# Conv block: group norms, iterated attention bases, depthwise and pointwise convolutions

A Trainium2 kernel in raw Bass, and a series of changes to it. Each change is traced through the code, then its result is given.

Each batch is group-normalised, split into fp16 high and low halves, run through three attention stages, rebuilt, normalised again, and passed through a depthwise and a pointwise convolution with pruning masks. Every engine runs its own instruction stream, and a batch body is looped B - 1 times and then run once more as the last. The eight PSUM banks are reused under several names: `lg_ps`, `dw_ps` and `mm_ps` for logits, depthwise and reconstruction, `tr_ps` for transposes, `up_ps` for the update, `pw_ps` for pointwise tiles, and bank 7 for statistics. All order between engines comes from semaphores, counted per batch by `nth` outside the setup. The tensor, scalar, vector and Pool engines start on the next batch during the pointwise loop, where `stat_a`, `spread_a`, `hi_a`, `turn_block` and `take_block` for batch b + 1 are interleaved.

## The inputs

The reference program's inputs, by name, type and shape:

~~~text
x: float32 [16, 512, 64, 64]
L0_conv_bases: float32 [1, 512, 64]
L1_conv_dw_w: float32 [512, 1, 3, 3]
L1_conv_dw_b: float32 [512]
L1_conv_bn1_g: float32 [512]
L1_conv_bn1_b: float32 [512]
L1_conv_bn1_m: float32 [512]
L1_conv_bn1_v: float32 [512]
L1_conv_pw_w: float32 [512, 512, 1, 1]
L1_conv_pw_b: float32 [512]
L1_conv_bn2_g: float32 [512]
L1_conv_bn2_b: float32 [512]
L1_conv_bn2_m: float32 [512]
L1_conv_bn2_v: float32 [512]
~~~

## The kernel

This version passes the check below. Parts that the changes do not touch are left out, as marked.

~~~python
from contextlib import ExitStack
import numpy as np
import concourse.bass as bass
from concourse import mybir
F32 = mybir.dt.float32
F16 = mybir.dt.float16
ALU = mybir.AluOpType
ACT = mybir.ActivationFunctionType
AX = mybir.AxisListType
P = 128
GROUP = 16
STAGES = 3
EPS_NORM = 1e-6
EPS_GN = 1e-5
EPS_BN = 1e-5
DW_THRESH = 4.0
PW_THRESH = 0.001
BASE_SCALE = 2.0 ** 10
ATTN_SCALE = 2.0 ** 14
PW_SCALE = 2.0 ** 6
PE_TAPS = 4
ROWS = 16
MM = 512
def below(x):
    return float(np.nextafter(np.float32(x), np.float32(0.0)))
def conv_preact_block(
    nc, x, bases, dw_w, dw_b, bn1_g, bn1_b, bn1_m, bn1_v, pw_w, pw_b, bn2_g, bn2_b, bn2_m, bn2_v, out,
):
    B, C, HH, WW = x.shape
    K = bases.shape[2]
    N = HH * WW
    T = C // P
    NT = N // P
    GRP = MM // K
    NG = NT // GRP
    NC = N // MM
    NR = HH // ROWS
    CH = ROWS * WW
    LOP = N // 4
    PW = WW + 2
    DVE_TAPS = 9 - PE_TAPS
    INV_N = 1.0 / N
    BLOCKS = [(i % 2, i // 2) for i in range(NT // 2)] + [(t, i) for t in (2, 3) for i in range(NT // 4)]
    EARLY = NT // 2
    EV_OWNER = ['v' if e in (0, 1, 3, 5, 8, 9, 12, 13, 15, 16, 18, 20, 23, 25, 27, 29, 31) else 'a' for e in range(NT)]
    AHEAD = NC - 1
    EV_DVE = EV_OWNER.count('v')
    EV_NTH = [EV_OWNER[:e + 1].count(EV_OWNER[e]) for e in range(NT)]
    assert C == 512 and K == 64 and CH == 2 * MM and T == 4
    xv = x.rearrange("b (t p) h w -> b t p (h w)", p=P)
    ov = out.rearrange("b (t p) h w -> b t p (h w)", p=P)
    w_dram = nc.dram_tensor("pw_split", [P, T * 2 * C], F16, kind="Internal").ap()
    with ExitStack() as ctx:
        def sb(name, shape, dt):
            return ctx.enter_context(nc.sbuf_tensor(name, shape, dt))
        step_of = {}
        def sem(name, per, unit=1):
            s = ctx.enter_context(nc.semaphore(name))
            step_of[s] = (per, unit)
            return s
        def nth(s, batch, k):
            per, unit = step_of[s]
            return batch * (per * unit) + k * unit
# ... lines 64 to 117 left out
        c2 = sb("c2", [P, T], F32)
        banks = ctx.enter_context(nc.psum_tensor("banks", [P, 8, MM], F32))
        lg_ps = [banks[:, g, :].rearrange("p (i k) -> p i k", k=K) for g in range(4)]
        dw_ps = [banks[:, 2 * i:2 * i + 2, :].rearrange("p a (h w) -> p (a h) w", w=WW) for i in range(3)]
        mm_ps = [banks[:, i, :] for i in range(6)]
        up_ps = banks[:, 6, :]
        rc_ps = banks[:, 6, :]
        up_t = banks[:, 6, 0:T * K].rearrange("p (t k) -> p t k", k=K)
        tr_ps = [banks[:, 4 + i, :].bitcast(F16) for i in range(3)]
        pw_ps = [banks[:, i, :] for i in (2, 3, 0, 1)]
        sum_ps = banks[:, 7, 0:1]
        st_ps = banks[:, 7, 0:2]
        sd_ps = banks[:, 7, 2:3]
        prm_in = sem("prm_in", 1, 16)
        w_in = sem("w_in", 1, 16)
        bas_in = sem("bas_in", 1, 16)
        const_ok = sem("const_ok", 1)
        setup_p = sem("setup_p", 1)
        setup_v = sem("setup_v", 1)
# ... lines 137 to 139 left out
        gate = ctx.enter_context(nc.semaphore("gate"))
# ... lines 141 to 213 left out
        SETUP_V = 13 + 4 * T
        def place_T(e):
            t, i = BLOCKS[e]
            return featT[:, 4 * i:4 * i + 4, :, t * P:(t + 1) * P]
        block = ctx.enter_context(nc.Block())
        @block.sync
        def _(sp):
            def load_x(batch, t):
                if t >= 2:
                    sp.wait_ge(a_lov, nth(a_lov, batch, t - 1))
                    sp.wait_ge(a_lop, nth(a_lop, batch, t - 1))
                sp.dma_start(x_st[t], xv[bass.ds(batch, 1), t].rearrange("a p n -> (a p) n")).then_inc(
                    x_in[t], 16)
# ... lines 227 to 256 left out
            sp.wait_ge(setup_v, SETUP_V)
            sp.dma_start(w_dram, w16[:].rearrange("p t s c -> p (t s c)")).then_inc(w_saved, 16)
            sp.wait_ge(setup_t, 2 + T)
            for t in range(T):
                load_x(0, t)
# ... lines 262 to 267 left out
        def _(pool):
            def lo_a(batch, t):
                pool.wait_ge(a_hi, nth(a_hi, batch, 2 * t + 2))
                pool.tensor_tensor(halves[t][:, 1, 0:LOP], x_st[t][:, 0:LOP],
                                   halves[t][:, 0, 0:LOP], ALU.subtract).then_inc(a_lop, 1)
            def pow_a(batch, t):
                pool.wait_ge(a_var, nth(a_var, batch, t + 1))
                pool.tensor_tensor(s_a, var_a, mhalf_c, ALU.pow).then_inc(a_pow, 1)
            def body(b, last):
                for s in range(STAGES):
                    for g in range(NG):
                        n = s * NG + g
                        pool.wait_ge(ahi_ok, nth(ahi_ok, b, n + 1))
                        pool.tensor_tensor(a_hl[:, g * GRP:(g + 1) * GRP, 1, :], attn[g % 2],
                                                     a_hl[:, g * GRP:(g + 1) * GRP, 0, :], ALU.subtract).then_inc(alo_ok, 1)
                    pool.wait_ge(n2_ok, nth(n2_ok, b, s + 1))
                    pool.tensor_tensor(rt, n2, half_c, ALU.pow).then_inc(rt_ok, 1)
                pool.wait_ge(a_lov, nth(a_lov, b, T))
                pool.sem_inc(gate, 1)
                pool.memset(pad[:], 0.0).then_inc(brd_ok, 1)
                def pow_c(t):
                    pool.wait_ge(c_var, nth(c_var, b, t + 1))
                    pool.tensor_tensor(s_c[t], var_c[t], mhalf_c, ALU.pow).then_inc(c_pow, 1)
                pow_c(0)
                pow_c(1)
                for t in range(T):
                    for j in range(NR):
                        n = t * NR + j
                        if j == 3 and t + 2 < T:
                            pow_c(t + 2)
                        pool.wait_ge(hhi_ok, nth(hhi_ok, b, n + 1))
                        pool.tensor_tensor(hid[:, 2 * j:2 * j + 2, t, 1, :], h32[n % 2],
                                                     hid[:, 2 * j:2 * j + 2, t, 0, :], ALU.subtract).then_inc(hlo_ok, 1)
                if not last:
                    pow_a(b + 1, 0)
                    for t in range(1, T):
                        pow_a(b + 1, t)
                        lo_a(b + 1, t - 1)
                    lo_a(b + 1, T - 1)
            pool.memset(ident[:], 0.0)
            pool.memset(ident16[:], 0.0)
            pool.memset(fold[:], 0.0)
# ... lines 310 to 315 left out
            pool.memset(half_c, 0.5)
            pool.memset(mhalf_c, -0.5).then_inc(setup_p, 1)
            pool.wait_ge(setup_p, 1)
            pool.affine_select(out=ident[:], in_=ident[:], compare_op=ALU.not_equal, fill=1.0, base=0,
                               pattern=[[-1, P]], channel_multiplier=1)
# ... lines 321 to 328 left out
            pool.affine_select(out=gv, in_=gv, compare_op=ALU.is_ge, fill=0.0, base=0,
                               pattern=[[-GROUP, P // GROUP], [0, GROUP]], channel_multiplier=1).then_inc(setup_p, 1)
            pool.wait_ge(setup_p, 2)
            pool.affine_select(out=fv, in_=fv, compare_op=ALU.not_equal, fill=1.0, base=-K,
                               pattern=[[0, 2], [-1, K]], channel_multiplier=1)
            pool.affine_select(out=gv, in_=gv, compare_op=ALU.is_ge, fill=0.0, base=GROUP - 1,
                               pattern=[[GROUP, P // GROUP], [0, GROUP]], channel_multiplier=-1).then_inc(const_ok, 1)
            pool.wait_ge(setup_v, 3)
            pool.tensor_tensor(prm[:, V1, :], prm[:, V1, :], mhalf_c.to_broadcast([P, T]), ALU.pow)
            pool.tensor_tensor(prm[:, V2, :], prm[:, V2, :], mhalf_c.to_broadcast([P, T]), ALU.pow).then_inc(setup_p, 1)
            pool.wait_ge(setup_v, 11)
            pool.tensor_tensor(work[:, 1, 0:K], work[:, 1, 0:K], half_c.to_broadcast([P, K]), ALU.pow).then_inc(setup_p, 1)
            for t in range(T):
                pow_a(0, t)
                lo_a(0, t)
            with pool.Fori(0, B - 1) as b:
                body(b, False)
            body(B - 1, True)
        @block.scalar
        def _(act):
            def hi_a(batch, t, h, b_free):
                act.wait_ge(a_norm, nth(a_norm, batch, t + 1))
                if b_free is not None and t < T - 1:
                    act.wait_ge(y_out[t], nth(y_out[t], b_free, 1))
                if t == T - 1:
                    act.wait_ge(a_lov, nth(a_lov, batch, t))
                    act.wait_ge(a_lop, nth(a_lop, batch, t))
                px = slice(h * N // 2, (h + 1) * N // 2)
                act.activation(halves[t][:, 0, px], x_st[t][:, px], ACT.Identity).then_inc(a_hi, 1)
            def squares(b, t):
                act.wait_ge(c_nmg, nth(c_nmg, b, t + 1))
                act.activation(pix32[:, :, t, :], feat[:, t, :].rearrange("p (j m) -> p j m", m=MM),
                               ACT.Square, bias=nmg[t], accum_out=sq[t]).then_inc(c_sq, 1)
            def image(b, t, j):
                if j == 0:
                    act.wait_ge(c_nb, nth(c_nb, b, t + 1))
                    if t == 0:
                        act.wait_ge(brd_ok, nth(brd_ok, b, 1))
                if t > 0:
                    act.wait_ge(tap_ok, nth(tap_ok, b, ((t - 1) * NR + min(j + 2, NR)) * DVE_TAPS))
                act.activation(img[:, 1 + j * ROWS:1 + (j + 1) * ROWS, 1:1 + WW],
                                         feat[:, t, j * CH:(j + 1) * CH].rearrange("p (h w) -> p h w", w=WW),
                                         ACT.Identity, bias=nb_c[t], scale=s_c[t]).then_inc(img_ok, 1)
            def diagonals(b, t):
                if t > 1:
                    act.wait_ge(dwp_ok, nth(dwp_ok, b, (t - 1) * NR))
                for k in range(PE_TAPS):
                    ins = act.activation(diag[:, t % 2, k, :], ident[:], ACT.Identity, scale=taps[:, t, k:k + 1])
                ins.then_inc(diag_ok, 1)
            def hidden(b, t, j):
                n = t * NR + j
                if t + 1 < T and j > 0:
                    image(b, t + 1, j - 1)
                act.wait_ge(tap_ok, nth(tap_ok, b, (n + 1) * DVE_TAPS))
                if n >= 2:
                    act.wait_ge(hlo_ok, nth(hlo_ok, b, n - 1))
                hv = h32[n % 2].rearrange("p a (h w) -> p (a h) w", w=WW)
                act.activation(hv, dw_ps[n % 3], ACT.Relu, bias=c1[:, t:t + 1]).then_inc(h32_ok, 1)
                if t + 1 < T and j == NR - 1:
                    image(b, t + 1, j)
                act.wait_ge(h32_ok, nth(h32_ok, b, n + 1))
                if t >= 2 and j == 0:
                    act.wait_ge(hmax_ok, nth(hmax_ok, b, t - 1))
                act.activation(hid[:, 2 * j:2 * j + 2, t, 1, :], h32[n % 2], ACT.Relu, bias=dwt_c,
                               accum_out=hov[t % 2][:, j:j + 1]).then_inc(hov_ok, 1)
                act.activation(hid[:, 2 * j:2 * j + 2, t, 0, :], h32[n % 2], ACT.Identity).then_inc(hhi_ok, 1)
            def result(b, u, j):
                n = u * NC + j
                act.wait_ge(pw_ok, nth(pw_ok, b, n + 1))
                if u > 0 and j % (NC // 2) == 0:
                    act.wait_ge(y_ok, nth(y_ok, b, 2 * u - 1 + j // (NC // 2)))
                act.activation(res[:, j * MM:(j + 1) * MM], pw_ps[n % 4], ACT.Relu,
                                       bias=c2[:, u:u + 1], scale=i2[:, u:u + 1]).then_inc(r_ok, 1)
            def over(b, u, j):
                n = u * NC + j
                act.wait_ge(r_ok, nth(r_ok, b, n + 1))
                if n >= 4:
                    act.wait_ge(rov_ok, nth(rov_ok, b, n - 3))
                else:
                    act.wait_ge(hlo_ok, nth(hlo_ok, b, T * NR - 1 + n // 2))
                if u >= 2 and j == 0:
                    act.wait_ge(rmax_ok, nth(rmax_ok, b, u - 1))
                act.activation(work[:, n % 4, :], res[:, j * MM:(j + 1) * MM], ACT.Relu, bias=pwt_c,
                               accum_out=rov[u % 2][:, j:j + 1]).then_inc(rov_ok, 1)
            def take_block(b, e):
                act.wait_ge(trx_ok, nth(trx_ok, b, e + 1))
                act.activation(place_T(e),
                               tr_ps[e % 3].rearrange("p (i s c) -> p i s c", s=2, c=P),
                               ACT.Identity).then_inc(eva_ok, 1)
            def body(b, last):
                def exponentials(s, g):
                    n = s * NG + g
                    act.wait_ge(sub_ok, nth(sub_ok, b, n + 1))
                    act.activation(logit[g % 2], logit[g % 2], ACT.Exp, scale=1.0 / BASE_SCALE).then_inc(exp_ok, 1)
                def high(s, g):
                    n = s * NG + g
                    act.wait_ge(att_ok, nth(att_ok, b, n + 1))
                    if g == 0 and s > 0:
                        act.wait_ge(up_ok, nth(up_ok, b, s))
                    act.activation(a_hl[:, g * GRP:(g + 1) * GRP, 0, :], attn[g % 2],
                                   ACT.Identity).then_inc(ahi_ok, 1)
# ... lines 430 to 477 left out
                for u in range(T):
                    for j in range(NC):
                        if not last and u == T - 1:
                            for e in (2 * j - 4, 2 * j - 3):
                                if e >= 0 and EV_OWNER[e] == 'a':
                                    take_block(b + 1, e)
                        result(b, u, j)
                        if j > 0:
                            over(b, u, j - 1)
                        if j == NC - 1:
                            over(b, u, j)
                        for k, at in enumerate(((1, 4), (1, 5), (2, 4), (2, 5), (3, 3), (3, 4), (3, 5), (3, 6))):
                            if not last and (u, j) == at:
                                hi_a(b + 1, k // 2, k % 2, b)
                if not last:
                    for e in range(EARLY - 4, EARLY):
                        if EV_OWNER[e] == 'a':
                            take_block(b + 1, e)
            for t in range(T):
                for h in range(1):
                    act.wait_ge(setup_t, 3 + t)
                    act.activation(w16[:, t, 0, :], banks[:, t, :], ACT.Identity).then_inc(setup_a, 1)
            for t in range(T):
                hi_a(0, t, 0, None)
                hi_a(0, t, 1, None)
            for e in range(EARLY):
                if EV_OWNER[e] == 'a':
                    take_block(0, e)
            with act.Fori(0, B - 1) as b:
                body(b, False)
            body(B - 1, True)
        @block.vector
        def _(dve):
            def stats_a(batch, t):
                dve.wait_ge(x_in[t], nth(x_in[t], batch, 1))
                for j in range(NC):
                    ins = dve.bn_stats(bn_s[:, j, :], x_st[t][:, j * MM:(j + 1) * MM])
                ins.then_inc(bns_ok, 1)
                dve.wait_ge(bns_ok, nth(bns_ok, batch, t + 1))
                dve.sem_inc(gate, 1)
                dve.bn_aggr(mv, bn_s[:].rearrange("p j s -> p (j s)")).then_inc(a_stat, 1)
            def spread_a(batch, t):
                dve.wait_ge(a_gm, nth(a_gm, batch, t + 1))
                dve.tensor_copy(gm, st_ps).then_inc(gmc_ok, 1)
                dve.wait_ge(gmc_ok, nth(gmc_ok, batch, t + 1))
                dve.tensor_tensor(dev, mv[:, 0:1], gm[:, 0:1], ALU.subtract).then_inc(dif_ok, 1)
                dve.wait_ge(dif_ok, nth(dif_ok, batch, t + 1))
                dve.tensor_tensor(dev, dev, dev, ALU.mult).then_inc(a_dev, 1)
            def scale_a(batch, t):
                dve.wait_ge(a_gv, nth(a_gv, batch, t + 1))
                dve.tensor_scalar(var_a, sd_ps, gm[:, 1:2], EPS_GN, ALU.add, ALU.add).then_inc(a_var, 1)
                dve.wait_ge(a_pow, nth(a_pow, batch, t + 1))
                dve.scalar_tensor_tensor(nb_a, gm[:, 0:1], -1.0, s_a, ALU.mult, ALU.mult).then_inc(a_nb, 1)
                dve.wait_ge(a_nb, nth(a_nb, batch, t + 1))
                dve.tensor_scalar(x_st[t], x_st[t], s_a, nb_a, ALU.mult, ALU.add).then_inc(a_norm, 1)
            def low_a(batch, t):
                dve.wait_ge(a_hi, nth(a_hi, batch, 2 * t + 2))
                dve.tensor_tensor(halves[t][:, 1, LOP:N], x_st[t][:, LOP:N],
                                  halves[t][:, 0, LOP:N], ALU.subtract).then_inc(a_lov, 1)
            def take_block(b, e):
                dve.wait_ge(trx_ok, nth(trx_ok, b, e + 1))
                dve.tensor_copy(place_T(e),
                                tr_ps[e % 3].rearrange("p (i s c) -> p i s c", s=2, c=P)).then_inc(evv_ok, 1)
            def softmax(b, n, g):
                dve.wait_ge(lg_ok, nth(lg_ok, b, n + 1))
                if n > 0:
                    dve.wait_ge(sub_ok, nth(sub_ok, b, n))
                dve.tensor_reduce(mx, lg_ps[g], AX.X, ALU.max).then_inc(max_ok, 1)
                dve.wait_ge(max_ok, nth(max_ok, b, n + 1))
                dve.tensor_tensor(logit[g % 2], lg_ps[g],
                                            mx.unsqueeze(2).to_broadcast([P, GRP, K]), ALU.subtract).then_inc(sub_ok, 1)
            def normalise(b, n, g):
                dve.wait_ge(exp_ok, nth(exp_ok, b, n + 1))
                if n > 0:
                    dve.wait_ge(att_ok, nth(att_ok, b, n))
                dve.tensor_reduce(sm, logit[g % 2], AX.X, ALU.add).then_inc(sm_ok, 1)
                dve.wait_ge(sm_ok, nth(sm_ok, b, n + 1))
                dve.reciprocal(ri, sm).then_inc(ri_ok, 1)
                dve.wait_ge(ri_ok, nth(ri_ok, b, n + 1))
                if n >= 2:
                    dve.wait_ge(alo_ok, nth(alo_ok, b, n - 1))
                    dve.wait_ge(asum_ok, nth(asum_ok, b, n - 1))
                dve.scalar_tensor_tensor(attn[g % 2], logit[g % 2], ATTN_SCALE,
                                                   ri.unsqueeze(2).to_broadcast([P, GRP, K]), ALU.mult, ALU.mult).then_inc(att_ok, 1)
            def total(b, n, g):
                dve.wait_ge(att_ok, nth(att_ok, b, n + 1))
                dve.tensor_reduce(asum[:, g, :], attn[g % 2].rearrange("p i k -> p k i"), AX.X,
                                  ALU.add).then_inc(asum_ok, 1)
            def rebase(b, s):
                dve.wait_ge(ssum_ok, nth(ssum_ok, b, s + 1))
                dve.tensor_scalar(den, sum_ps, EPS_NORM * ATTN_SCALE, EPS_NORM, ALU.add, ALU.mult).then_inc(den_ok, 1)
                dve.wait_ge(den_ok, nth(den_ok, b, 3 * s + 1))
                dve.wait_ge(rt_ok, nth(rt_ok, b, s + 1))
# ... lines 571 to 573 left out
                dve.wait_ge(den_ok, nth(den_ok, b, 3 * s + 3))
                dve.tensor_scalar(base, up_ps, den, BASE_SCALE, ALU.mult, ALU.mult).then_inc(base_ok, 1)
                if s < STAGES - 1:
                    dve.wait_ge(bhi_ok, nth(bhi_ok, b, s + 1))
                    dve.tensor_tensor(b_hl[:, :, 1, :], up_t, b_hl[:, :, 0, :], ALU.subtract).then_inc(blo_ok, 1)
                else:
                    dve.wait_ge(bhi_ok, nth(bhi_ok, b, s + 1))
                    dve.tensor_tensor(bT[:, 1, :], base, bT[:, 0, :], ALU.subtract).then_inc(blo_ok, 1)
            def add_x(b, t, j):
                if j % 2 == 0:
                    dve.wait_ge(xr_in[j // 2], nth(xr_in[j // 2], b, t + 1))
                dve.wait_ge(rec_ok, nth(rec_ok, b, t * NC + j + 1))
                dve.scalar_tensor_tensor(
                    feat[:, t, j * MM:(j + 1) * MM], mm_ps[(t * NC + j) % 6] if t < 2 else rc_ps,
                    1.0 / (BASE_SCALE * ATTN_SCALE), stage[:, j * MM:(j + 1) * MM], ALU.mult, ALU.add,
                    accum_out=sums[t][:, j:j + 1]).then_inc(x1_ok, 1)
            def sum_c(b, t):
                dve.wait_ge(x1_ok, nth(x1_ok, b, (t + 1) * NC))
                dve.tensor_reduce(sm1[t], sums[t], AX.X, ALU.add).then_inc(c_sum, 1)
            def mean_c(b, t):
                dve.wait_ge(c_gm, nth(c_gm, b, t + 1))
                dve.tensor_scalar(nmg[t], st_ps[:, 0:1], -INV_N, None, ALU.mult).then_inc(c_nmg, 1)
            def var_c_(b, t):
                dve.wait_ge(c_gv, nth(c_gv, b, t + 1))
                dve.tensor_scalar(var_c[t], sd_ps, INV_N, EPS_GN, ALU.mult, ALU.add).then_inc(c_var, 1)
            def bias_c(b, t):
                dve.wait_ge(c_pow, nth(c_pow, b, t + 1))
                dve.tensor_tensor(nb_c[t], nmg[t], s_c[t], ALU.mult).then_inc(c_nb, 1)
# ... lines 602 to 622 left out
            def prune(b, t):
                dve.wait_ge(hov_ok, nth(hov_ok, b, (t + 1) * NR))
                dve.tensor_reduce(hm1, hov[t % 2], AX.X, ALU.add).then_inc(hmax_ok, 1)
                dve.wait_ge(hmax_ok, nth(hmax_ok, b, t + 1))
                dve.tensor_scalar(mask1[:, t:t + 1], hm1, 0.0, None, ALU.is_gt).then_inc(mask1_ok, 1)
                dve.wait_ge(mask1_ok, nth(mask1_ok, b, t + 1))
                if t == 0:
                    dve.wait_ge(wl_in, nth(wl_in, b, 1))
                dve.tensor_scalar(w16[:, t], w16[:, t], mask1[:, t:t + 1], None, ALU.mult).then_inc(w_ok, 1)
            def finish(b, u):
                dve.wait_ge(rov_ok, nth(rov_ok, b, (u + 1) * NC))
                dve.tensor_reduce(rm1, rov[u % 2], AX.X, ALU.add).then_inc(rmax_ok, 1)
                dve.wait_ge(rmax_ok, nth(rmax_ok, b, u + 1))
                dve.tensor_scalar(mask2, rm1, 0.0, None, ALU.is_gt).then_inc(mask2_ok, 1)
                dve.wait_ge(mask2_ok, nth(mask2_ok, b, u + 1))
                for h in range(2):
                    px = slice(h * N // 2, (h + 1) * N // 2)
                    dve.scalar_tensor_tensor(feat[:, u, px], res[:, px], mask2, feat[:, u, px],
                                             ALU.mult, ALU.add).then_inc(y_ok, 1)
            def body(b, last):
                softmax(b, 0, 0)
                normalise(b, 0, 0)
                take_block(b, 23)
                total(b, 0, 0)
                take_block(b, 25)
                softmax(b, 1, 1)
                take_block(b, 27)
                normalise(b, 1, 1)
                take_block(b, 29)
                total(b, 1, 1)
                softmax(b, 2, 2)
                take_block(b, 31)
                for s in range(STAGES):
                    for g in range(3 if s == 0 else 0, NG + 1):
                        if g < NG:
                            softmax(b, s * NG + g, g)
                        if g >= 1:
                            normalise(b, s * NG + g - 1, g - 1)
                            total(b, s * NG + g - 1, g - 1)
                    if s == STAGES - 1:
                        for g in range(2):
# ... lines 664 to 689 left out
                else:
# ... lines 691 to 709 left out
                    take_block(nb, 5)
                    spread_a(nb, 3)
                    scale_a(nb, 3)
                    take_block(nb, 8)
                    take_block(nb, 9)
                    low_a(nb, 2)
                    take_block(nb, 12)
                    take_block(nb, 13)
                    take_block(nb, 15)
                    low_a(nb, 3)
                    finish(b, 3)
                    for e in (16, 18, 20):
                        take_block(nb, e)
            n = [0]
            def step(ins):
                n[0] += 1
                ins.then_inc(setup_v, 1)
                dve.wait_ge(setup_v, n[0])
            dve.wait_ge(setup_t, 1)
            step(dve.tensor_copy(prm[:], banks[:, 7, 0:10 * T].rearrange("p (i t) -> p i t", t=T)))
            step(dve.tensor_scalar(prm[:, V1, :], prm[:, V1, :], EPS_BN, None, ALU.add))
            step(dve.tensor_scalar(prm[:, V2, :], prm[:, V2, :], EPS_BN, None, ALU.add))
            dve.wait_ge(setup_p, 3)
            step(dve.tensor_tensor(prm[:, G1, :], prm[:, G1, :], prm[:, V1, :], ALU.mult))
            step(dve.tensor_tensor(prm[:, G2, :], prm[:, G2, :], prm[:, V2, :], ALU.mult))
# ... lines 735 to 739 left out
            step(dve.tensor_tensor(work[:, 2, 0:T * K], work[:, 0, 0:T * K], work[:, 0, 0:T * K], ALU.mult))
            dve.wait_ge(setup_t, 2)
            step(dve.tensor_copy(work[:, 1, 0:K], up_ps[:, 0:K]))
            dve.wait_ge(setup_p, 4)
            step(dve.tensor_scalar(work[:, 1, 0:K], work[:, 1, 0:K], EPS_NORM, None, ALU.add))
            step(dve.reciprocal(work[:, 1, 0:K], work[:, 1, 0:K]))
# ... lines 746 to 769 left out
        def _(pe):
            mm = nc.tensor.matmul
            def stat_a(batch, t):
                pe.wait_ge(a_stat, nth(a_stat, batch, t + 1))
                mm(st_ps, gavg[:], mv, start=True, stop=True).then_inc(a_gm, 1)
            def spread_a(batch, t):
                pe.wait_ge(a_dev, nth(a_dev, batch, t + 1))
                mm(sd_ps, gavg[:], dev, start=True, stop=True).then_inc(a_gv, 1)
            def logits(bh, g, tiles):
                for i in range(GRP):
                    nt = g * GRP + i
                    px = slice(nt * P, (nt + 1) * P)
                    for t in tiles:
                        for fs, bs in ((0, 0), (0, 1), (1, 0)):
                            ins = mm(lg_ps[g][:, i, :], halves[t][:, fs, px], bh[:, t, bs, :],
                                     start=(i == 0 and t == 0 and fs + bs == 0),
                                     stop=(t == T - 1 and fs == 1), skip_group_check=True)
                return ins
            def turn_block(b, e):
                if e >= 3:
                    own, ev = (evv_ok, EV_NTH[e - 3]) if EV_OWNER[e - 3] == 'v' else (eva_ok, EV_NTH[e - 3])
                    pe.wait_ge(own, nth(own, b, ev))
                pe.sem_inc(gate, 1)
                t, blk = BLOCKS[e]
                out_v = tr_ps[e % 3].rearrange("p (i s c) -> p i s c", s=2, c=P)
                for i in range(4):
                    for fs in range(2):
                        px = slice((4 * blk + i) * P, (4 * blk + i + 1) * P)
                        ins = nc.tensor.transpose(out_v[:, i, fs, :], halves[t][:, fs, px], ident16[:])
                ins.then_inc(trx_ok, 1)
            def turn_attn(b, g):
                pe.wait_ge(alo_ok, nth(alo_ok, b, (STAGES - 1) * NG + g + 1))
                if g >= 2:
                    pe.wait_ge(aTv_ok, nth(aTv_ok, b, g - 1))
                pe.sem_inc(gate, 1)
                for i in range(GRP):
                    ins = nc.tensor.transpose(tr_ps[g % 2][:, i * P:(i + 1) * P],
                                              a_hl[:, g * GRP + i].rearrange("p s k -> p (s k)"), ident16[:])
                ins.then_inc(tra_ok, 1)
            def update(b, s, g):
                for i in range(GRP):
                    nt = g * GRP + i
                    first, end = nt == 0, nt == NT - 1
                    mm(up_ps, a_hl[:, nt].rearrange("p s k -> p (s k)"), featT[:, nt, 0, :],
                       start=first, stop=False, skip_group_check=True)
                    ins = mm(up_ps[0:K], a_hl[:, nt, 0, :], featT[:, nt, 1, :],
                             start=False, stop=end, skip_group_check=True)
                return ins
            def recon(b, c):
                t, j = c // NC, c % NC
                o = mm_ps[c % 6] if t < 2 else rc_ps
                if t >= 2:
                    pe.wait_ge(x1_ok, nth(x1_ok, b, c))
                elif c >= 6:
                    pe.wait_ge(x1_ok, nth(x1_ok, b, c - 5))
                mm(o, bT[:, 0, t * P:(t + 1) * P], aT[:, 4 * j:4 * j + 4, :], start=True, stop=False)
                mm(o, bT[0:K, 1, t * P:(t + 1) * P], aT[0:K, 4 * j:4 * j + 4, :],
                   start=False, stop=True).then_inc(rec_ok, 1)
            def depthwise(b, n):
# ... lines 829 to 833 left out
                if n >= 3:
                    pe.wait_ge(h32_ok, nth(h32_ok, b, n - 2))
                for h in range(2):
                    c = 2 * NC + NC // 2 + 2 * (n - 1) + h
                    if n > 0 and c < T * NC:
                        recon(b, c)
                    pe.wait_ge(img_ok, nth(img_ok, b, t * NR + min(j + 1 + h, NR)))
                    o = banks[:, 2 * (n % 3) + h, :].rearrange("p (h w) -> p h w", w=WW)
                    for k in range(PE_TAPS):
# ... lines 843 to 845 left out
                        if n == 0 and k % 2 == 0:
                            recon(b, 2 * NC + 2 * h + k // 2)
                ins.then_inc(dwp_ok, 1)
            def pointwise(b, u, j, tiles):
                n = u * NC + j
                for t in tiles:
                    if t == 0 and n >= 4:
                        pe.wait_ge(r_ok, nth(r_ok, b, n - 3))
                    elif t == 0:
                        pe.wait_ge(h32_ok, nth(h32_ok, b, T * NR - 2 + n // 2 * 2))
                    if t == T - 1 and u == 0:
                        pe.wait_ge(hlo_ok, nth(hlo_ok, b, t * NR + j // 2 + 1))
                    if n == 0:
                        pe.wait_ge(w_ok, nth(w_ok, b, t + 1))
                    for ws, hs in ((0, 0), (0, 1), (1, 0)):
                        ins = mm(pw_ps[n % 4], w16[:, t, ws, u * P:(u + 1) * P], hid[:, j, t, hs, :],
                                 start=(t == 0 and ws + hs == 0), stop=(t == T - 1 and ws == 1))
                if tiles[-1] == T - 1:
                    ins.then_inc(pw_ok, 1)
            def body(b, last):
                for s in range(STAGES):
                    if s == 0:
                        for g in range(NG):
                            logits(b0_hl, g, [0])
                        for g in range(NG):
# ... lines 871 to 874 left out
                            logits(b0_hl, g, [2])
                        for e in range(EARLY, EARLY + 5):
                            turn_block(b, e)
                        pe.wait_ge(a_lov, nth(a_lov, b, T))
                        pe.wait_ge(a_lop, nth(a_lop, b, T))
                        for g in range(NG):
                            logits(b0_hl, g, [T - 1]).then_inc(lg_ok, 1)
                        for e in range(EARLY + 5, NT):
                            turn_block(b, e)
                        pe.wait_ge(evv_ok, nth(evv_ok, b, EV_DVE))
                        pe.wait_ge(eva_ok, nth(eva_ok, b, NT - EV_DVE))
                    else:
                        pe.wait_ge(blo_ok, nth(blo_ok, b, s))
                        for g in range(NG):
                            logits(b_hl, g, range(T)).then_inc(lg_ok, 1)
                    for g in range(NG):
                        pe.wait_ge(alo_ok, nth(alo_ok, b, s * NG + g + 1))
                        ins = update(b, s, g)
                    ins.then_inc(up_ok, 1)
                    if s == STAGES - 1:
                        turn_attn(b, 0)
                        turn_attn(b, 1)
                    pe.wait_ge(asum_ok, nth(asum_ok, b, (s + 1) * NG))
                    for half in range(2):
                        for g in range(NG):
                            ins = mm(sum_ps[half * K:(half + 1) * K], asum[:, g, :], one_c,
                                     start=(g == 0), stop=(g == NG - 1))
                    ins.then_inc(ssum_ok, 1)
                    pe.wait_ge(upc_ok, nth(upc_ok, b, s + 1))
                    mm(up_ps, fold[:], upd, start=True, stop=True).then_inc(fold_ok, 1)
                    if s == STAGES - 1:
                        for g in range(2, NG):
                            turn_attn(b, g)
                    if s < STAGES - 1:
# ... lines 909 to 911 left out
                        for t in range(T):
                            ins = nc.tensor.transpose(up_t[:, t, :], base[0:K, t * P:(t + 1) * P], ident[0:K, 0:K])
                        ins.then_inc(bt_ok, 1)
                pe.wait_ge(blo_ok, nth(blo_ok, b, STAGES))
                pe.wait_ge(aTv_ok, nth(aTv_ok, b, 2))
                pe.wait_ge(aTa_ok, nth(aTa_ok, b, 2))
                def mean_c(t):
                    pe.wait_ge(c_sum, nth(c_sum, b, t + 1))
                    if t > 0:
                        pe.wait_ge(c_var, nth(c_var, b, t))
                    mm(st_ps[:, 0:1], gavg[:], sm1[t], start=True, stop=True).then_inc(c_gm, 1)
                def var_c_(t):
                    pe.wait_ge(c_sq, nth(c_sq, b, t + 1))
                    mm(sd_ps, gavg[:], sq[t], start=True, stop=True).then_inc(c_gv, 1)
                for c in range(NC):
                    recon(b, c)
                mean_c(0)
                for c in range(NC, 2 * NC):
                    if c == NC + AHEAD:
                        var_c_(0)
                    recon(b, c)
                mean_c(1)
                for n in range(T * NR):
                    if n % NR == 1 and n < 3 * NR:
                        var_c_(1 + n // NR)
                    if n % NR == 3 and n < NC:
                        mean_c(2 + n // NR)
                    depthwise(b, n)
                for j in range(4):
                    pointwise(b, 0, j, range(T - 1))
                for u in range(T):
                    for j in range(NC):
                        pointwise(b, u, j, [T - 1] if u * NC + j < 4 else range(T))
                        if last:
                            continue
                        for t, at in enumerate(((0, 2), (0, 7), (2, 5), (3, 4))):
                            if (u, j) == at:
                                stat_a(b + 1, t)
                        for t, at in enumerate(((0, 3), (1, 2), (2, 6), (3, 5))):
                            if (u, j) == at:
                                spread_a(b + 1, t)
                        if u == T - 1:
                            if j == 1:
                                pe.wait_ge(a_lov, nth(a_lov, b + 1, 2))
                                pe.wait_ge(a_lop, nth(a_lop, b + 1, 2))
                            for e in range(max(2 * j - 2, 0), 2 * j if j < NC - 1 else EARLY):
                                turn_block(b + 1, e)
                if not last:
                    pe.wait_ge(r_ok, nth(r_ok, b, T * NC))
            pe.wait_ge(const_ok, 1)
            pe.wait_ge(prm_in, 16 * 11)
            nc.tensor.transpose(banks[:, 7, 0:10 * T], prm_rows, ident[0:10 * T, 0:10 * T]).then_inc(setup_t, 1)
            pe.wait_ge(setup_v, 10)
            for t in range(T):
                ins = mm(up_ps[:, 0:K], onesf, work[:, 2, t * K:(t + 1) * K], start=(t == 0), stop=(t == T - 1))
            ins.then_inc(setup_t, 1)
            pe.wait_ge(w_in, 16)
            for t in range(T):
                for u in range(T):
                    ins = mm(banks[:, t, u * P:(u + 1) * P], stage[:, u * C + t * P:u * C + (t + 1) * P], scaled,
                             start=True, stop=True)
                ins.then_inc(setup_t, 1)
            for t in range(T):
                stat_a(0, t)
# ... lines 976 to 981 left out
_INS = ['x', 'L0_conv_bases', 'L1_conv_dw_w', 'L1_conv_dw_b', 'L1_conv_bn1_g', 'L1_conv_bn1_b', 'L1_conv_bn1_m',
        'L1_conv_bn1_v', 'L1_conv_pw_w', 'L1_conv_pw_b', 'L1_conv_bn2_g', 'L1_conv_bn2_b', 'L1_conv_bn2_m',
        'L1_conv_bn2_v']
def kernel(**inputs):
# ... lines 986 to 991 left out
    for name in _INS:
        a = _np.ascontiguousarray(inputs[name])
        arrays[f"in_{name}_dram"] = a
        args.append(nc.dram_tensor(f"in_{name}_dram", a.shape, _mybir.dt.from_np(a.dtype), kind="ExternalInput").ap())
    shape = inputs['x'].shape
    args.append(nc.dram_tensor("out_0_dram", shape, _mybir.dt.float32, kind="ExternalOutput").ap())
# ... lines 998 to 1001 left out
~~~

## The check

Each version is built for the chip and then run in the instruction-level simulator with its race detector on. The run must end, and the outputs must be finite and agree with the reference within bounds. A version can fail by a data race (a PSUM bank conflict among them), a semaphore race, a deadlock, NaN or inf, wrong values, a read of memory that it has not written, or a refusal by the build. The simulator fills memory that was never written with NaN and refuses most reads of bytes that still belong to an earlier tile.

## Change 1, to the kernel above

~~~diff
--- before.py
+++ after.py
@@ -889,6 +889,10 @@
                             logits(b_hl, g, range(T)).then_inc(lg_ok, 1)
                     for g in range(NG):
                         pe.wait_ge(alo_ok, nth(alo_ok, b, s * NG + g + 1))
+                        if s == 0:
+                            done = max(NT - NC + 2 * g + 2, NT - 2)
+                            pe.wait_ge(evv_ok, nth(evv_ok, b, EV_OWNER[:done].count('v')))
+                            pe.wait_ge(eva_ok, nth(eva_ok, b, EV_OWNER[:done].count('a')))
                         ins = update(b, s, g)
                     ins.then_inc(up_ok, 1)
                     if s == STAGES - 1:
@@ -944,10 +948,10 @@
                         pointwise(b, u, j, [T - 1] if u * NC + j < 4 else range(T))
                         if last:
                             continue
-                        for t, at in enumerate(((0, 2), (0, 7), (2, 5), (3, 4))):
+                        for t, at in enumerate(((0, 3), (1, 0), (2, 6), (3, 4))):
                             if (u, j) == at:
                                 stat_a(b + 1, t)
-                        for t, at in enumerate(((0, 3), (1, 2), (2, 6), (3, 5))):
+                        for t, at in enumerate(((0, 4), (1, 2), (2, 7), (3, 4))):
                             if (u, j) == at:
                                 spread_a(b + 1, t)
                         if u == T - 1:
~~~

The change adds per-group `evv_ok` and `eva_ok` waits before each stage-0 `update` and moves several next-batch `stat_a` and `spread_a` calls within the pointwise loop. Two things are to be checked: whether the vector engine can signal each `a_stat` and `a_dev` without tensor-engine work queued behind the wait for it, and whether the `done` counts are always reached before `update` needs them.

Five of the eight calls move one step later and two stay, so less tensor-engine work is queued behind those waits. What now stands ahead of them is one more `pointwise`: (0, 3) and (0, 4) await `hlo_ok` from Pool, and (0, 4), (1, 0), (2, 6) and (2, 7) await `r_ok` 1, 5, 19 and 20. Results with u = 0 await only `pw_ok`, and their `over` calls `r_ok` with `hlo_ok` or `rov_ok`. From `r_ok` 18 to 20 the scalar engine adds only `pw_ok`, `r_ok` and `rov_ok` waits and, in `over(b, 2, 0)`, `rmax_ok` 1, which the `y_ok` 3 awaited by `result(b, 2, 0)` already implies. None of these needs further vector-engine work: `w_ok` 4, awaited at (0, 0), already follows the last depthwise taps.

`spread_a(b + 1, 3)` alone moves earlier, to (3, 4). The vector engine reaches its half after `take_block(nb, 5)`, and block 5 is turned at (3, 3). `a_gm` 4 comes from `stat_a` in the same step; `gmc_ok`, `dif_ok` and `a_dev` are the vector engine's own.

With NT = 32 and NC = 8, `done` is 30, 30, 30, 32, giving at most 17 `evv_ok` and 15 `eva_ok`. The kept waits on `EV_DVE` = 17 and `NT - EV_DVE` = 15 stand above the loop, so each new wait is already met.

Verdict: it passes the check.

Result: the version passed the check.

## Change 2, on top of change 1

This one passes the check and is taken as given; some later changes start from it.

~~~diff
--- before.py
+++ after.py
@@ -124,7 +124,7 @@
         rc_ps = banks[:, 6, :]
         up_t = banks[:, 6, 0:T * K].rearrange("p (t k) -> p t k", k=K)
         tr_ps = [banks[:, 4 + i, :].bitcast(F16) for i in range(3)]
-        pw_ps = [banks[:, i, :] for i in (2, 3, 0, 1)]
+        pw_ps = [banks[:, i, :] for i in (2, 3, 4, 5)] + [banks[:, (2, 3, 0, 1)[n % 4], :] for n in range(4, T * NC)]
         sum_ps = banks[:, 7, 0:1]
         st_ps = banks[:, 7, 0:2]
         sd_ps = banks[:, 7, 2:3]
@@ -397,7 +397,7 @@
                 act.wait_ge(pw_ok, nth(pw_ok, b, n + 1))
                 if u > 0 and j % (NC // 2) == 0:
                     act.wait_ge(y_ok, nth(y_ok, b, 2 * u - 1 + j // (NC // 2)))
-                act.activation(res[:, j * MM:(j + 1) * MM], pw_ps[n % 4], ACT.Relu,
+                act.activation(res[:, j * MM:(j + 1) * MM], pw_ps[n], ACT.Relu,
                                        bias=c2[:, u:u + 1], scale=i2[:, u:u + 1]).then_inc(r_ok, 1)
             def over(b, u, j):
                 n = u * NC + j
@@ -486,13 +486,15 @@
                             over(b, u, j - 1)
                         if j == NC - 1:
                             over(b, u, j)
-                        for k, at in enumerate(((1, 4), (1, 5), (2, 4), (2, 5), (3, 3), (3, 4), (3, 5), (3, 6))):
+                        for k, at in enumerate(((1, 4), (1, 5), (2, 4), (2, 5), (3, 4), (3, 5))):
                             if not last and (u, j) == at:
                                 hi_a(b + 1, k // 2, k % 2, b)
                 if not last:
                     for e in range(EARLY - 4, EARLY):
                         if EV_OWNER[e] == 'a':
                             take_block(b + 1, e)
+                    for h in range(2):
+                        hi_a(b + 1, T - 1, h, b)
             for t in range(T):
                 for h in range(1):
                     act.wait_ge(setup_t, 3 + t)
@@ -649,9 +651,9 @@
                 take_block(b, 27)
                 normalise(b, 1, 1)
                 take_block(b, 29)
+                take_block(b, 31)
                 total(b, 1, 1)
                 softmax(b, 2, 2)
-                take_block(b, 31)
                 for s in range(STAGES):
                     for g in range(3 if s == 0 else 0, NG + 1):
                         if g < NG:
@@ -716,8 +718,8 @@
                     take_block(nb, 12)
                     take_block(nb, 13)
                     take_block(nb, 15)
+                    finish(b, 3)
                     low_a(nb, 3)
-                    finish(b, 3)
                     for e in (16, 18, 20):
                         take_block(nb, e)
             n = [0]
@@ -858,7 +860,7 @@
                     if n == 0:
                         pe.wait_ge(w_ok, nth(w_ok, b, t + 1))
                     for ws, hs in ((0, 0), (0, 1), (1, 0)):
-                        ins = mm(pw_ps[n % 4], w16[:, t, ws, u * P:(u + 1) * P], hid[:, j, t, hs, :],
+                        ins = mm(pw_ps[n], w16[:, t, ws, u * P:(u + 1) * P], hid[:, j, t, hs, :],
                                  start=(t == 0 and ws + hs == 0), stop=(t == T - 1 and ws == 1))
                 if tiles[-1] == T - 1:
                     ins.then_inc(pw_ok, 1)
@@ -881,8 +883,6 @@
                             logits(b0_hl, g, [T - 1]).then_inc(lg_ok, 1)
                         for e in range(EARLY + 5, NT):
                             turn_block(b, e)
-                        pe.wait_ge(evv_ok, nth(evv_ok, b, EV_DVE))
-                        pe.wait_ge(eva_ok, nth(eva_ok, b, NT - EV_DVE))
                     else:
                         pe.wait_ge(blo_ok, nth(blo_ok, b, s))
                         for g in range(NG):
~~~

## Change 3, on top of change 2

~~~diff
--- before.py
+++ after.py
@@ -854,7 +854,7 @@
                     if t == 0 and n >= 4:
                         pe.wait_ge(r_ok, nth(r_ok, b, n - 3))
                     elif t == 0:
-                        pe.wait_ge(h32_ok, nth(h32_ok, b, T * NR - 2 + n // 2 * 2))
+                        pe.wait_ge(h32_ok, nth(h32_ok, b, T * NR - 2 + n // 2))
                     if t == T - 1 and u == 0:
                         pe.wait_ge(hlo_ok, nth(hlo_ok, b, t * NR + j // 2 + 1))
                     if n == 0:
~~~

The change lowers the `h32_ok` count that `pointwise` awaits for its third and fourth tiles by one. Two things are to be checked: whether that count covers the last `hidden` read of the `dw_ps` slot whose banks `pw_ps[2]` and `pw_ps[3]` occupy, and whether the later tiles in banks 0 and 1 are still ordered after the final `dw_ps[0]` read.

Tiles n = 2 and 3 use `pw_ps[2]` and `pw_ps[3]`, banks 4 and 5, which are `dw_ps[2]`. `hidden` reads `dw_ps[n % 3]` for n = 0 to 15, so its last read of that slot is n = 14, the 15th `h32_ok` increment. The new count is 16 - 2 + 1 = 15. That read follows `tap_ok` 75, so the vector engine's writes to the slot are finished as well. Tiles 0 and 1 keep 14, which is n = 13, the last user of banks 2 and 3.

Banks 0 and 1 are next written by n = 6 and 7, and `hidden` n = 15 is the last reader of `dw_ps[0]`. Before that, `pointwise(b, 0, 0, [T - 1])` waits `w_ok` 4. The fourth increment comes from `prune(b, 3)`, which waits `hov_ok` 16. The scalar engine issues that `hov_ok` activation only after `act.wait_ge(h32_ok, nth(h32_ok, b, n + 1))` has seen 16.

The final `dw_ps[0]` read therefore precedes both tiles. A lower count on the same semaphore can close no circle of waits.

Verdict: it passes the check.

Result: the version passed the check.

## Change 4, to the kernel above

~~~diff
--- before.py
+++ after.py
@@ -124,7 +124,7 @@
         rc_ps = banks[:, 6, :]
         up_t = banks[:, 6, 0:T * K].rearrange("p (t k) -> p t k", k=K)
         tr_ps = [banks[:, 4 + i, :].bitcast(F16) for i in range(3)]
-        pw_ps = [banks[:, i, :] for i in (2, 3, 0, 1)]
+        pw_ps = [banks[:, i, :] for i in (2, 3, 4, 5)] + [banks[:, (2, 3, 0, 1)[n % 4], :] for n in range(4, T * NC)]
         sum_ps = banks[:, 7, 0:1]
         st_ps = banks[:, 7, 0:2]
         sd_ps = banks[:, 7, 2:3]
@@ -649,9 +649,9 @@
                 take_block(b, 27)
                 normalise(b, 1, 1)
                 take_block(b, 29)
+                take_block(b, 31)
                 total(b, 1, 1)
                 softmax(b, 2, 2)
-                take_block(b, 31)
                 for s in range(STAGES):
                     for g in range(3 if s == 0 else 0, NG + 1):
                         if g < NG:
@@ -716,8 +716,8 @@
                     take_block(nb, 12)
                     take_block(nb, 13)
                     take_block(nb, 15)
+                    finish(b, 3)
                     low_a(nb, 3)
-                    finish(b, 3)
                     for e in (16, 18, 20):
                         take_block(nb, e)
             n = [0]
@@ -858,7 +858,7 @@
                     if n == 0:
                         pe.wait_ge(w_ok, nth(w_ok, b, t + 1))
                     for ws, hs in ((0, 0), (0, 1), (1, 0)):
-                        ins = mm(pw_ps[n % 4], w16[:, t, ws, u * P:(u + 1) * P], hid[:, j, t, hs, :],
+                        ins = mm(pw_ps[n], w16[:, t, ws, u * P:(u + 1) * P], hid[:, j, t, hs, :],
                                  start=(t == 0 and ws + hs == 0), stop=(t == T - 1 and ws == 1))
                 if tiles[-1] == T - 1:
                     ins.then_inc(pw_ok, 1)
@@ -881,14 +881,16 @@
                             logits(b0_hl, g, [T - 1]).then_inc(lg_ok, 1)
                         for e in range(EARLY + 5, NT):
                             turn_block(b, e)
-                        pe.wait_ge(evv_ok, nth(evv_ok, b, EV_DVE))
-                        pe.wait_ge(eva_ok, nth(eva_ok, b, NT - EV_DVE))
                     else:
                         pe.wait_ge(blo_ok, nth(blo_ok, b, s))
                         for g in range(NG):
                             logits(b_hl, g, range(T)).then_inc(lg_ok, 1)
                     for g in range(NG):
                         pe.wait_ge(alo_ok, nth(alo_ok, b, s * NG + g + 1))
+                        if s == 0:
+                            done = max(NT - NC + 2 * g + 2, NT - 2)
+                            pe.wait_ge(evv_ok, nth(evv_ok, b, EV_OWNER[:done].count('v')))
+                            pe.wait_ge(eva_ok, nth(eva_ok, b, EV_OWNER[:done].count('a')))
                         ins = update(b, s, g)
                     ins.then_inc(up_ok, 1)
                     if s == STAGES - 1:
~~~

The change lengthens `pw_ps`, indexes it by `n` in `pointwise`, reorders `take_block` and `finish`, and replaces the full stage-0 evacuation wait with per-group waits. Two things are to be checked: whether the `done` counts cover the `featT` blocks and transpose bank that each `update` touches, and whether `result` reads, for every `n`, the bank that `pointwise` wrote.

`tr_ps[2]` is bank 6, shared with `up_ps`, and the last block with e % 3 == 2 is 29. `done` is 30, 30, 30, 32, so block 29 is evacuated before the first `update`. Group g reads column blocks 2g and 2g + 1 of every t. The latest of these is e = 25 + 2g, and `done` is at least 26 + 2g. The first place holds.

`pointwise` writes `pw_ps[n]`, while `result` still reads `pw_ps[n % 4]`, and the list now begins with banks 2, 3, 4, 5. For n = 22, step (2, 6), `pointwise` fills bank 0 and `result` reads bank 4. At (3, 1), n = 25, the tensor engine awaits `r_ok` 22, which reaches n = 21. The `a_lov` and `a_lop` waits there rest on `a_hi` 4, signalled at (2, 5). `turn_block(b + 1, 0)` has no evacuation wait and transposes into `tr_ps[0]`, bank 4.

No wait puts the n = 22 read ahead of that write, a pairing the Trainium skill's PSUM page calls a collision. The misread tiles are also wrong values, but outputs are compared only after the run.

Verdict: it fails with a data race.

Result: the version failed with a data race.

~~~text
PsumBankConflict: PSUM bank conflict (core 0): PE WRITE(banks) and the earlier Activation READ(banks) both use PSUM bank 4, partitions 0-31, and nothing orders them: the earlier instruction is Activation instruction #194 and engine PE is only synchronized with Activation instructions through #193. Two engines may not access one 2048-byte PSUM bank within the same 32-partition quadrant at the same time, reads included and whether or not their bytes overlap (here partitions 0-127 on Activation and 0-127 on PE): the bank is one single-ported RAM per partition and the hardware does not arbitrate. On trn2 the NEFF runs to completion and NRT reports TRAINIUM_NC_ERROR_TYPE_PSUM_COLLISION (NRT_EXEC_COMPLETED_WITH_ERR, code 1004), a colliding read can return corrupted data and a colliding Activation or DVE write is mostly dropped; measured for every pairing of a PE write, an Activation read or write and a DVE read or write in one block, clean across quadrants and across banks. Order the two with a semaphore wait, or put them on different banks. (neuron-cc's scheduler fences such pairs, in a pass concourse does not run; Tile serializes the accesses to each PSUM bank.)
[cut]
~~~

## Change 5, on top of change 2

~~~diff
--- before.py
+++ after.py
@@ -854,7 +854,7 @@
                     if t == 0 and n >= 4:
                         pe.wait_ge(r_ok, nth(r_ok, b, n - 3))
                     elif t == 0:
-                        pe.wait_ge(h32_ok, nth(h32_ok, b, T * NR - 2 + n // 2 * 2))
+                        pe.wait_ge(h32_ok, nth(h32_ok, b, T * NR - 2 + n // 2))
                     if t == T - 1 and u == 0:
                         pe.wait_ge(hlo_ok, nth(hlo_ok, b, t * NR + j // 2 + 1))
                     if n == 0:
@@ -948,10 +948,10 @@
                         pointwise(b, u, j, [T - 1] if u * NC + j < 4 else range(T))
                         if last:
                             continue
-                        for t, at in enumerate(((0, 3), (1, 0), (2, 6), (3, 4))):
+                        for t, at in enumerate(((0, 2), (0, 7), (2, 5), (3, 4))):
                             if (u, j) == at:
                                 stat_a(b + 1, t)
-                        for t, at in enumerate(((0, 4), (1, 2), (2, 7), (3, 4))):
+                        for t, at in enumerate(((0, 3), (1, 2), (2, 6), (3, 5))):
                             if (u, j) == at:
                                 spread_a(b + 1, t)
                         if u == T - 1:
~~~

The change lowers the `h32_ok` count for the third and fourth pointwise tiles and shifts several `stat_a` and `spread_a` calls in the pointwise loop. Two things are to be checked: whether the lower count covers the last reader of the banks behind `pw_ps[2]` and `pw_ps[3]`, and whether each `a_stat` and `a_dev` can arrive without tensor-engine work queued after its wait.

`pw_ps[2]` and `pw_ps[3]` are banks 4 and 5, the slot `dw_ps[2]`. Of the 16 `hidden` passes the last with n % 3 == 2 is n = 14, the 15th `h32_ok` increment, and the new count is 14 + 1 = 15. Banks 0 and 1 wait for n = 6 and 7, behind `w_ok` 4. That rests on `prune(b, 3)`, `hov_ok` 16 and so `h32_ok` 16.

Each tensor `spread_a` stands behind its `stat_a`: (0, 2) and (0, 3), (0, 7) and (1, 2), (2, 5) and (2, 6), (3, 4) and (3, 5). These are the positions printed in the kernel, whose vector order up to `spread_a(nb, 3)` in that branch is unaltered. `a_stat` 3 needs `x_in[2]`, hence `a_lov` 1 and `a_lop` 1. They rest on `hi_a` at (1, 5) and the `a_gv` of (1, 2), ahead of (2, 5). `a_stat` 4 rests likewise on (2, 5) and (2, 6).

`a_dev` 4 follows `take_block(nb, 5)`, turned at (3, 3), and `a_gm` from (3, 4). `low_a(nb, 2)`, which awaits the later `hi_a` calls, comes after it.

Verdict: it passes the check.

Result: the version passed the check.

## Change 6, on top of change 2

~~~diff
--- before.py
+++ after.py
@@ -718,8 +718,8 @@
                     take_block(nb, 12)
                     take_block(nb, 13)
                     take_block(nb, 15)
+                    low_a(nb, 3)
                     finish(b, 3)
-                    low_a(nb, 3)
                     for e in (16, 18, 20):
                         take_block(nb, e)
             n = [0]
@@ -854,7 +854,7 @@
                     if t == 0 and n >= 4:
                         pe.wait_ge(r_ok, nth(r_ok, b, n - 3))
                     elif t == 0:
-                        pe.wait_ge(h32_ok, nth(h32_ok, b, T * NR - 2 + n // 2 * 2))
+                        pe.wait_ge(h32_ok, nth(h32_ok, b, T * NR - 2 + n // 2))
                     if t == T - 1 and u == 0:
                         pe.wait_ge(hlo_ok, nth(hlo_ok, b, t * NR + j // 2 + 1))
                     if n == 0:
@@ -948,10 +948,10 @@
                         pointwise(b, u, j, [T - 1] if u * NC + j < 4 else range(T))
                         if last:
                             continue
-                        for t, at in enumerate(((0, 3), (1, 0), (2, 6), (3, 4))):
+                        for t, at in enumerate(((0, 2), (0, 7), (2, 5), (3, 4))):
                             if (u, j) == at:
                                 stat_a(b + 1, t)
-                        for t, at in enumerate(((0, 4), (1, 2), (2, 7), (3, 4))):
+                        for t, at in enumerate(((0, 3), (1, 2), (2, 6), (3, 5))):
                             if (u, j) == at:
                                 spread_a(b + 1, t)
                         if u == T - 1:
~~~

The change puts `low_a(nb, 3)` before `finish(b, 3)`, lowers an `h32_ok` count in `pointwise`, and shifts `stat_a` and `spread_a` calls. Two things are to be checked: whether the `a_hi` that `low_a` awaits can arrive without `finish(b, 3)` having run, and whether the lower count covers the last reader of the banks behind `pw_ps[2]` and `pw_ps[3]`.

`low_a(nb, 3)` awaits `a_hi` 8, the second `hi_a(b + 1, T - 1, h, b)` behind the scalar engine's result loop. Ahead of it, `take_block` of block 14 needs `turn_block` 14 at (3, 7), which needs block 11, taken by the scalar engine at the start of its (3, 7). `hi_a` then awaits `a_norm` 4, `a_lov` 3 and `a_lop` 3. The first two come from `scale_a(nb, 3)` and `low_a(nb, 2)`, earlier on the vector queue, and Pool's needs `a_hi` 6 from (3, 5). `finish(b, 3)` raises `rmax_ok` to 4 and `y_ok` to 8, while `over` awaits at most 2 and `result` at most 6. None of this needs `finish(b, 3)`.

Banks 4 and 5 are `dw_ps[2]`, read last by `hidden` n = 14, and the count 14 + 1 = 15 is that read's increment. Banks 0 and 1 follow `w_ok` 4, hence `hov_ok` 16 and `h32_ok` 16.

The `stat_a` and `spread_a` steps are those printed in the kernel. The vector engine signals `a_dev` 4 ahead of the swapped lines, needing block 5 from (3, 3) and `a_gm` from (3, 4).

Verdict: it passes the check.

Result: the version passed the check.

## Change 7, on top of change 2

~~~diff
--- before.py
+++ after.py
@@ -651,9 +651,9 @@
                 take_block(b, 27)
                 normalise(b, 1, 1)
                 take_block(b, 29)
-                take_block(b, 31)
                 total(b, 1, 1)
                 softmax(b, 2, 2)
+                take_block(b, 31)
                 for s in range(STAGES):
                     for g in range(3 if s == 0 else 0, NG + 1):
                         if g < NG:
@@ -854,7 +854,7 @@
                     if t == 0 and n >= 4:
                         pe.wait_ge(r_ok, nth(r_ok, b, n - 3))
                     elif t == 0:
-                        pe.wait_ge(h32_ok, nth(h32_ok, b, T * NR - 2 + n // 2 * 2))
+                        pe.wait_ge(h32_ok, nth(h32_ok, b, T * NR - 2 + n // 2))
                     if t == T - 1 and u == 0:
                         pe.wait_ge(hlo_ok, nth(hlo_ok, b, t * NR + j // 2 + 1))
                     if n == 0:
@@ -948,10 +948,10 @@
                         pointwise(b, u, j, [T - 1] if u * NC + j < 4 else range(T))
                         if last:
                             continue
-                        for t, at in enumerate(((0, 3), (1, 0), (2, 6), (3, 4))):
+                        for t, at in enumerate(((0, 2), (0, 7), (2, 5), (3, 4))):
                             if (u, j) == at:
                                 stat_a(b + 1, t)
-                        for t, at in enumerate(((0, 4), (1, 2), (2, 7), (3, 4))):
+                        for t, at in enumerate(((0, 3), (1, 2), (2, 6), (3, 5))):
                             if (u, j) == at:
                                 spread_a(b + 1, t)
                         if u == T - 1:
~~~

The change moves `take_block(b, 31)` after `softmax(b, 2, 2)`, lowers an `h32_ok` count in `pointwise`, and shifts `stat_a` and `spread_a` calls. Two things are to be checked: whether nothing `softmax(b, 2, 2)` awaits depends on block 31 being evacuated, and whether the lower count covers the last reader of the banks behind `pw_ps[2]` and `pw_ps[3]`.

`softmax(b, 2, 2)` awaits `lg_ok` 3, `sub_ok` 2 and its own `max_ok`. The four stage-0 `lg_ok` increments come from `logits(b0_hl, g, [T - 1])`, which the tensor engine issues ahead of `for e in range(EARLY + 5, NT)`, the loop that turns blocks 21 to 31. `total(b, 1, 1)` awaits only `att_ok` 2, raised by `normalise(b, 1, 1)` above it. Neither needs block 31. Its evacuation is the 17th `evv_ok`, awaited in the printed lines of this batch only before `update` with g = 3, where `done` is 32. Groups 0 to 2 ask for 16, which `take_block(b, 29)` supplies.

`pw_ps[2]` and `pw_ps[3]` are banks 4 and 5, the slot `dw_ps[2]`. `hidden` reads it last at n = 14, the 15th `h32_ok` increment, and 16 - 2 + 1 is 15. Banks 0 and 1 are written from n = 6 on, behind `w_ok` 4. `prune(b, 3)` gives that after `hov_ok` 16, itself issued after `h32_ok` 16.

The `stat_a` and `spread_a` steps are those printed in the kernel. `a_dev` 4 at (3, 5) needs nothing later from the tensor engine than block 5 from (3, 3) and `a_gm` from (3, 4).

Verdict: it passes the check.

Result: the version passed the check.

## Change 8, on top of change 2

~~~diff
--- before.py
+++ after.py
@@ -42,8 +42,8 @@
     INV_N = 1.0 / N
     BLOCKS = [(i % 2, i // 2) for i in range(NT // 2)] + [(t, i) for t in (2, 3) for i in range(NT // 4)]
     EARLY = NT // 2
-    EV_OWNER = ['v' if e in (0, 1, 3, 5, 8, 9, 12, 13, 15, 16, 18, 20, 23, 25, 27, 29, 31) else 'a' for e in range(NT)]
-    AHEAD = NC - 1
+    EV_VECTOR = (0, 1, 3, 5, 8, 9, 12, 13, 15, 16, 18, 20, 23, 25, 27, 29, 31)
+    EV_OWNER = ['v' if e in EV_VECTOR else 'a' for e in range(NT)]
     EV_DVE = EV_OWNER.count('v')
     EV_NTH = [EV_OWNER[:e + 1].count(EV_OWNER[e]) for e in range(NT)]
     assert C == 512 and K == 64 and CH == 2 * MM and T == 4
@@ -279,7 +279,8 @@
                         n = s * NG + g
                         pool.wait_ge(ahi_ok, nth(ahi_ok, b, n + 1))
                         pool.tensor_tensor(a_hl[:, g * GRP:(g + 1) * GRP, 1, :], attn[g % 2],
-                                                     a_hl[:, g * GRP:(g + 1) * GRP, 0, :], ALU.subtract).then_inc(alo_ok, 1)
+                                           a_hl[:, g * GRP:(g + 1) * GRP, 0, :],
+                                           ALU.subtract).then_inc(alo_ok, 1)
                     pool.wait_ge(n2_ok, nth(n2_ok, b, s + 1))
                     pool.tensor_tensor(rt, n2, half_c, ALU.pow).then_inc(rt_ok, 1)
                 pool.wait_ge(a_lov, nth(a_lov, b, T))
@@ -297,7 +298,7 @@
                             pow_c(t + 2)
                         pool.wait_ge(hhi_ok, nth(hhi_ok, b, n + 1))
                         pool.tensor_tensor(hid[:, 2 * j:2 * j + 2, t, 1, :], h32[n % 2],
-                                                     hid[:, 2 * j:2 * j + 2, t, 0, :], ALU.subtract).then_inc(hlo_ok, 1)
+                                           hid[:, 2 * j:2 * j + 2, t, 0, :], ALU.subtract).then_inc(hlo_ok, 1)
                 if not last:
                     pow_a(b + 1, 0)
                     for t in range(1, T):
@@ -337,7 +338,8 @@
             pool.tensor_tensor(prm[:, V1, :], prm[:, V1, :], mhalf_c.to_broadcast([P, T]), ALU.pow)
             pool.tensor_tensor(prm[:, V2, :], prm[:, V2, :], mhalf_c.to_broadcast([P, T]), ALU.pow).then_inc(setup_p, 1)
             pool.wait_ge(setup_v, 11)
-            pool.tensor_tensor(work[:, 1, 0:K], work[:, 1, 0:K], half_c.to_broadcast([P, K]), ALU.pow).then_inc(setup_p, 1)
+            pool.tensor_tensor(work[:, 1, 0:K], work[:, 1, 0:K], half_c.to_broadcast([P, K]),
+                               ALU.pow).then_inc(setup_p, 1)
             for t in range(T):
                 pow_a(0, t)
                 lo_a(0, t)
@@ -367,8 +369,8 @@
                 if t > 0:
                     act.wait_ge(tap_ok, nth(tap_ok, b, ((t - 1) * NR + min(j + 2, NR)) * DVE_TAPS))
                 act.activation(img[:, 1 + j * ROWS:1 + (j + 1) * ROWS, 1:1 + WW],
-                                         feat[:, t, j * CH:(j + 1) * CH].rearrange("p (h w) -> p h w", w=WW),
-                                         ACT.Identity, bias=nb_c[t], scale=s_c[t]).then_inc(img_ok, 1)
+                               feat[:, t, j * CH:(j + 1) * CH].rearrange("p (h w) -> p h w", w=WW),
+                               ACT.Identity, bias=nb_c[t], scale=s_c[t]).then_inc(img_ok, 1)
             def diagonals(b, t):
                 if t > 1:
                     act.wait_ge(dwp_ok, nth(dwp_ok, b, (t - 1) * NR))
@@ -398,7 +400,7 @@
                 if u > 0 and j % (NC // 2) == 0:
                     act.wait_ge(y_ok, nth(y_ok, b, 2 * u - 1 + j // (NC // 2)))
                 act.activation(res[:, j * MM:(j + 1) * MM], pw_ps[n], ACT.Relu,
-                                       bias=c2[:, u:u + 1], scale=i2[:, u:u + 1]).then_inc(r_ok, 1)
+                               bias=c2[:, u:u + 1], scale=i2[:, u:u + 1]).then_inc(r_ok, 1)
             def over(b, u, j):
                 n = u * NC + j
                 act.wait_ge(r_ok, nth(r_ok, b, n + 1))
@@ -496,9 +498,8 @@
                     for h in range(2):
                         hi_a(b + 1, T - 1, h, b)
             for t in range(T):
-                for h in range(1):
-                    act.wait_ge(setup_t, 3 + t)
-                    act.activation(w16[:, t, 0, :], banks[:, t, :], ACT.Identity).then_inc(setup_a, 1)
+                act.wait_ge(setup_t, 3 + t)
+                act.activation(w16[:, t, 0, :], banks[:, t, :], ACT.Identity).then_inc(setup_a, 1)
             for t in range(T):
                 hi_a(0, t, 0, None)
                 hi_a(0, t, 1, None)
@@ -547,7 +548,7 @@
                 dve.tensor_reduce(mx, lg_ps[g], AX.X, ALU.max).then_inc(max_ok, 1)
                 dve.wait_ge(max_ok, nth(max_ok, b, n + 1))
                 dve.tensor_tensor(logit[g % 2], lg_ps[g],
-                                            mx.unsqueeze(2).to_broadcast([P, GRP, K]), ALU.subtract).then_inc(sub_ok, 1)
+                                  mx.unsqueeze(2).to_broadcast([P, GRP, K]), ALU.subtract).then_inc(sub_ok, 1)
             def normalise(b, n, g):
                 dve.wait_ge(exp_ok, nth(exp_ok, b, n + 1))
                 if n > 0:
@@ -560,7 +561,8 @@
                     dve.wait_ge(alo_ok, nth(alo_ok, b, n - 1))
                     dve.wait_ge(asum_ok, nth(asum_ok, b, n - 1))
                 dve.scalar_tensor_tensor(attn[g % 2], logit[g % 2], ATTN_SCALE,
-                                                   ri.unsqueeze(2).to_broadcast([P, GRP, K]), ALU.mult, ALU.mult).then_inc(att_ok, 1)
+                                         ri.unsqueeze(2).to_broadcast([P, GRP, K]),
+                                         ALU.mult, ALU.mult).then_inc(att_ok, 1)
             def total(b, n, g):
                 dve.wait_ge(att_ok, nth(att_ok, b, n + 1))
                 dve.tensor_reduce(asum[:, g, :], attn[g % 2].rearrange("p i k -> p k i"), AX.X,
@@ -854,7 +856,7 @@
                     if t == 0 and n >= 4:
                         pe.wait_ge(r_ok, nth(r_ok, b, n - 3))
                     elif t == 0:
-                        pe.wait_ge(h32_ok, nth(h32_ok, b, T * NR - 2 + n // 2 * 2))
+                        pe.wait_ge(h32_ok, nth(h32_ok, b, T * NR - 2 + n // 2))
                     if t == T - 1 and u == 0:
                         pe.wait_ge(hlo_ok, nth(hlo_ok, b, t * NR + j // 2 + 1))
                     if n == 0:
@@ -931,7 +933,7 @@
                     recon(b, c)
                 mean_c(0)
                 for c in range(NC, 2 * NC):
-                    if c == NC + AHEAD:
+                    if c == 2 * NC - 1:
                         var_c_(0)
                     recon(b, c)
                 mean_c(1)
~~~

The change names the vector-owned blocks `EV_VECTOR`, replaces `AHEAD` by `2 * NC - 1`, drops a one-pass loop, reflows lines, and lowers an `h32_ok` count in `pointwise`. Two things are to be checked: whether `var_c_(0)` keeps a valid place with no remaining use of `AHEAD`, and whether the lower count covers the last reader of the banks behind `pw_ps[2]` and `pw_ps[3]`.

The printed kernel reads `AHEAD` at one line, `if c == NC + AHEAD`, with NC = 8 and AHEAD = 7. The new `2 * NC - 1` is the same 15, so `var_c_(0)` still precedes the `recon` with c = 15. It awaits `c_sq` 1, which `squares` gives after `c_nmg` 1. That follows `c_gm` 1 from `mean_c(0)`, issued before this loop. `EV_VECTOR` holds the same 17 blocks, so owners and counts stay, and the one-pass loop still yields one `setup_a` increment per t.

Tiles n = 2 and 3 write banks 4 and 5, the slot `dw_ps[2]`. The last of the 16 `hidden` passes to read it is n = 14, the 15th `h32_ok` increment, and the new count is 14 + 1 = 15.

Banks 0 and 1, read last by n = 15, are written by n = 6 and 7. Those come behind `w_ok` 4 in `pointwise(b, 0, 0, [T - 1])`. `prune(b, 3)` raises it after `hov_ok` 16, whose activation was issued after `h32_ok` 16.

Verdict: it passes the check.

Result: the version passed the check.
